# A change to a kernel

A Trainium2 kernel in raw Bass. Each change is traced through the code before it is run; then its result is given, and at the end why.

## The inputs

From the reference program:

~~~python
kernel_name = 'mk_xattn_ffn_d2_seqx_r8_c3dc7c'
~~~

The reference program's inputs, by name, type and shape:

~~~text
x: float32 [8, 128, 512]
ctx_4096: float32 [8, 128, 512]
L0_xattn_Wq: float32 [1536, 512]
L0_xattn_Wk: float32 [384, 512]
L0_xattn_Wv: float32 [384, 512]
L0_xattn_Wo: float32 [512, 1536]
L0_ffn_gate_w: float32 [512, 8]
L0_ffn_up_w: float32 [512, 1024]
L0_ffn_down_w: float32 [1024, 512]
L0_ffn_fc1_w: float32 [512, 256]
L0_ffn_fc2_w: float32 [256, 512]
L0_ffn_expert_w: float32 [256, 256]
L0_ffn_ln_gamma: float32 [512]
L0_ffn_ln_beta: float32 [512]
L1_xattn_Wq: float32 [512, 4096]
L1_xattn_bq: float32 [4096]
L1_xattn_Wkv: float32 [512, 2048]
L1_xattn_bkv: float32 [2048]
L1_xattn_Wo: float32 [4096, 512]
L1_xattn_bo: float32 [512]
L1_ffn_W: float32 [512, 512]
L1_ffn_b: float32 [512]
L1_ffn_A: float32 [512, 32]
L1_ffn_Bmat: float32 [32, 512]
L1_ffn_LiMEs: float32 [8, 32]
~~~

## The kernel

This version passes the check below. Parts that the changes do not touch are left out, as marked.

~~~python
from contextlib import ExitStack
import numpy as np
import concourse.bass as bass
from concourse import mybir
F32 = mybir.dt.float32
F32R = mybir.dt.float32r
ALU = mybir.AluOpType
ACT = mybir.ActivationFunctionType
AX = mybir.AxisListType
RMAX = bass.bass_isa.ReduceOp.max
P = 128
NB = 8
HID = 512
KT = HID // P
TOK = NB * P
HALF = TOK // 2
G = 4
NE = 8
RANK = 32
LN_EPS = 1e-5
class Attention:
    def __init__(self, name, kv_heads, hd, sources, bias, kv0, q0, o0, halves, tail=None):
        self.name, self.kv_heads, self.hd, self.sources, self.bias = name, kv_heads, hd, sources, bias
# ... lines 24 to 26 left out
        self.scale = float(1.0 / np.sqrt(hd))
        self.score_banks = self.keys * G // 512
        self.tiles = 3 if hd == 96 else G
# ... lines 30 to 32 left out
        self.packed = hd == 96
# ... lines 34 to 63 left out
    def order(self, it, last=False):
# ... lines 65 to 69 left out
        before = it - 1 if self.packed and it else 0
# ... lines 71 to 91 left out
    def wait_bank(self, pe, S, it, kind, n, q_drained=-1, last=False, drained=None):
        order = self.order(it, last)
        first = order.index((kind, n))
        for at in range(max(first, 4), first + (self.score_banks if kind == "s" else 1)):
# ... lines 96 to 144 left out
        self.gate_split_lo = sem(f"{prefix}_gate_split_lo")
        self.gate = sem(f"{prefix}_gate")
        self.gate_copied = sem(f"{prefix}_gate_copied")
        self.route_top = sem(f"{prefix}_route_top")
        self.route = sem(f"{prefix}_route")
        self.lin = sem(f"{prefix}_lin")
        self.lin_hi = sem(f"{prefix}_lin_hi")
        self.lin_lo = sem(f"{prefix}_lin_lo")
        self.up = sem(f"{prefix}_up")
        self.relu = sem(f"{prefix}_relu")
        self.sq = sem(f"{prefix}_sq")
        self.h_hi = sem(f"{prefix}_h_hi")
        self.h_lo = sem(f"{prefix}_h_lo")
        self.down = sem(f"{prefix}_down")
        self.added = sem(f"{prefix}_added")
        self.scaled = sem(f"{prefix}_scaled")
        self.x_done = sem(f"{prefix}_x_done")
        self.beta_added = sem(f"{prefix}_beta_added")
class Ffn1Sems:
    def __init__(self, sem, prefix):
        self.z = sem(f"{prefix}_z")
        self.z_evac = sem(f"{prefix}_z_evac")
        self.small = sem(f"{prefix}_small")
        self.dve = sem(f"{prefix}_dve")
        self.allmax = sem(f"{prefix}_allmax")
        self.exp = sem(f"{prefix}_exp")
        self.w = sem(f"{prefix}_w")
        self.wT = sem(f"{prefix}_wT")
        self.wT_evac = sem(f"{prefix}_wT_evac")
        self.pmix = sem(f"{prefix}_pmix")
        self.zp = sem(f"{prefix}_zp")
# ... lines 176 to 181 stand in the diff
        self.H_added = sem(f"{prefix}_H_added")
        self.delta = sem(f"{prefix}_delta")
        self.moved = sem(f"{prefix}_moved")
        self.done = sem(f"{prefix}_done")
        self.moved_done = sem(f"{prefix}_moved_done")
        self.b_added = sem(f"{prefix}_b_added")
def build_program(nc, A, out):
    L0 = Attention("L0", 4, 96, 2, False, kv0=0, q0=0, o0=0, halves=0,
                   tail=[("x", 0), ("x", 1), ("s", 6), ("s", 6), ("s", 7), ("s", 7), ("x", 2), ("x", 3),
                         ("lin", 0), ("lin", 1), ("x", 4), ("x", 5)])
    L1 = Attention("L1", 8, 128, 1, True, kv0=4, q0=7, o0=7, halves=4,
                   tail=[("x", 0), ("s", 6), ("x", 1), ("s", 7), ("x", 2), ("x", 3), ("h", 0), ("x", 4), ("h", 1),
                         ("x", 5), ("z", 0), ("x", 6), ("h", 2), ("x", 7), ("h", 3), ("z", 1)]
                   + [("h", b) for b in range(4, NB)])
    FC1 = L0.kv_heads - 1
    EXPERT = L0.kv_heads
    UP = EXPERT + 1
    FC2 = L0.kv_heads
    DOWN = FC2 + 1
    F1_A = L1.kv0 + L1.kv_heads
    F1_W = L1.q0 + L1.kv_heads
    with ExitStack() as ctx:
        def sb(name, shape, dt=F32, stack=ctx):
            return stack.enter_context(nc.sbuf_tensor(name, shape, dt))
        def sem(name):
            return ctx.enter_context(nc.semaphore(name))
        x = sb("x", [P, NB, HID])
        xT_hi = sb("xT_hi", [P, KT, TOK], F32R)
        xT_lo = sb("xT_lo", [P, KT, TOK], F32R)
        cT_hi = sb("cT_hi", [P, KT, TOK], F32R)
        cT_lo = sb("cT_lo", [P, KT, TOK], F32R)
# ... lines 213 to 222 left out
        ident = sb("ident", [P, P])
# ... lines 224 to 233 left out
        gate_raw = sb("gate_raw", [P, KT, NE])
        gate_hi, gate_lo = sb("gate_hi", [P, KT, NE], F32R), sb("gate_lo", [P, KT, NE], F32R)
        top8 = sb("top8", [P, NB, 8])
        route = sb("route", [P, NB])
        with ExitStack() as st:
            qT = sb("qT", [P, G, TOK], stack=st)
            kT = sb("kT", [P, NB * 2 * P], stack=st)
            vT = sb("vT", [P, 2 * TOK], stack=st)
# ... lines 242 to 246 left out
        with ExitStack() as st:
            h_hi, h_lo = sb("h_hi", [P, KT, TOK], F32R, st), sb("h_lo", [P, KT, TOK], F32R, st)
            acc = sb("acc", [P, NB, HID], stack=st)
            relu = sb("relu", [P, 2, HALF], stack=st)
            gamma = sb("gamma", [P, HID], stack=st)
            h_f = sb("h_f", [P, 2, HALF], stack=st)
            beta = sb("beta", [P, HID], stack=st)
        with ExitStack() as st:
            ZH = RANK + NE
            zT = sb("zT", [ZH, TOK], stack=st)
            zp = sb("zp", [RANK, TOK], stack=st)
            wT = sb("wT", [NE, HALF], stack=st)
            b_raw = sb("b_raw", [3 * RANK, HID], stack=st)
            limes = sb("limes", [NE, RANK], stack=st)
            pick = sb("pick", [ZH, 2 * NE], stack=st)
            z_bias = sb("z_bias", [ZH, 1], stack=st)
            b_bc = sb("b_bc", [P, HID], stack=st)
            moved = sb("moved", [P, 2, HID], stack=st)
            AC = HALF // P
            hd = sb("hd", [P, 2, AC, NE], stack=st)
            absmax = sb("absmax", [P, 2], stack=st)
            allmax = sb("allmax", [P, 2], stack=st)
            lg = [sb(f"lg{i}", [P, AC, NE], stack=st) for i in range(8)]
            row = [sb(f"row{i}", [P, AC], stack=st) for i in range(6)]
            top8b = sb("top8b", [P, AC, 8], stack=st)
            HI, LO, AGAIN = slice(0, RANK), slice(RANK, 2 * RANK), slice(2 * RANK, 3 * RANK)
            b3 = sb("b3", [3 * RANK, HID], F32R, st)
            zp3 = sb("zp3", [3 * RANK, TOK], F32R, st)
        work = ctx.enter_context(nc.psum_tensor("work", [P, 4, 512], F32))
        pt = ctx.enter_context(nc.psum_tensor("pt", [P, 2, 512], F32))
        ov = ctx.enter_context(nc.psum_tensor("ov", [P, 512], F32))
        yb = ctx.enter_context(nc.psum_tensor("yb", [P, 512], F32))
        y2 = [yb, ov]
# ... lines 280 to 285 stand in the diff
            if L.double and b % 2:
                return (pT_hi, pT_lo)[part][:, 1, :].rearrange("p (g q) -> p g q", g=G)
            return (oT_hi, oT_lo)[part][:, :, :]
        ov_heads = ov[:, :].rearrange("p (g q) -> p g q", g=G)
        SPARE = slice(1536, 2048)
        third = 32
        def q_of(L, norm=None):
            return (q0_hi, q0_lo) if L.packed and norm is None else (q_hi, q_lo)
        def o_of(L):
            return (o0_hi, o0_lo) if L.packed else (o_hi, o_lo)
        def k_place(t, rows, u):
            src, half = u // 4, u // 2 % 2
            dst = t[rows, :].rearrange("p (b s k) -> p b s k", b=NB, k=P)
            return dst[:, 4 * half:4 * half + 4, src, :]
        def v3_of(t):
            return (q_raw[:, SPARE], o_raw[:, SPARE], bo_bc[:, :])[t]
        def v3_hi(t, v):
            return v[:, :].rearrange("p (j t c) -> p j t c", t=3, c=third)[:, :, t, :]
        def kv_tiles(t):
            both = t[:, :].rearrange("p (n c) -> p n c", c=P)
            return both[:, :, 0:L0.hd], both[:, :, L0.hd:P]
        def kv_raws():
            return (kv_raw[:, 0:768].rearrange("p (n c) -> p n c", c=L0.hd),
                    kv_raw[:, 768:1024].rearrange("p (n c) -> p n c", c=third))
        def kv_rows(L):
            return P if L.packed else L.hd
        def kv_place(L, u):
            src, half = u // 4, u // 2 % 2
            if u % 2:
                at = src * TOK + half * HALF
                return vT[0:kv_rows(L), at:at + HALF], 1
            dst = kT[0:L.hd, 0:NB * L.keys].rearrange("p (b s k) -> p b s k", b=NB, k=P)
            return dst[:, 4 * half:4 * half + 4, src, :], 0
        def q_parts(L, t, half):
            at = slice(half * HALF, (half + 1) * HALF)
            if L.tiles == G:
                return [((slice(0, L.hd), t, at), slice(0, L.hd))]
            third = L.hd // 3
            return [((slice(0, L.hd), t, at), slice(0, L.hd)),
                    ((slice(third * t, third * (t + 1)), 3, at), slice(L.hd, P))]
        def o_parts(L):
            if L.tiles == G:
                return [((slice(0, L.hd),), (slice(0, L.hd),))]
            third = L.hd // 3
            return [((slice(0, L.hd), slice(0, 3)), (slice(0, L.hd), slice(0, 3)))]\
                + [((slice(L.hd, P), t), (slice(third * t, third * (t + 1)), 3)) for t in range(3)]
        def y_buf(L, b):
            return pt[:, 1, :] if L.double and b % 2 else yb[:, :]
# ... lines 334 to 339 left out
        def x_bank(n, b):
            if n is N[0]:
                return (pt[:, 0, :], pt[:, 1, :], ov[:, :], yb[:, :])[b % 4]
            return pt[:, b % 2, :] if n is N[2] else work[:, n.banks[b], :]
# ... lines 344 to 367 left out
        f1 = Ffn1Sems(sem, "f1")
        block = ctx.enter_context(nc.Block())
        @block.sync
        def _(sp):
# ... lines 372 to 380 left out
            def load_q(it):
                tiles = q_raw[:, 0:1536].rearrange("p (k t c) -> p k t c", k=KT, c=P)
                heads = A["l0_q"][it].rearrange("p (k c) -> p k c", k=KT)
                fourth = heads[:, :, 3 * L0.hd:4 * L0.hd].rearrange("p k (t c) -> p k t c", t=3)
                for k in range(KT):
                    sp.dma_start(tiles[:, k, :, 0:L0.hd], heads[:, k, 0:3 * L0.hd].rearrange("p (t c) -> p t c", t=3))\
                        .then_inc(q_loaded if k == KT - 1 else q_parts_loaded, 16)
                    sp.dma_start(tiles[:, k, :, L0.hd:P], fourth[:, k, :, :]).then_inc(q_parts_loaded, 16)
# ... lines 389 to 392 left out
            sp.dma_start(ident[:, :], A["ident"]).then_inc(const_loaded, 16)
# ... lines 394 to 426 left out
            for dst, src in ((limes, "LiMEs"), (pick, "pick"), (b_bc, "b"), (z_bias, "z_bias")):
                sp.dma_start(dst[:, :], A[src]).then_inc(ffn1_loaded, 16)
            for rows in (HI, LO, AGAIN):
                sp.dma_start(b_raw[rows, :], A["Bmat"]).then_inc(ffn1_loaded, 16)
            for n, b in enumerate(DELTAS[2:5]):
                sp.wait_ge(f1.done, n + 1)
                sp.dma_start(out[b], x[:, b, :]).then_inc(out_stored, 16)
            for n, b in enumerate(DELTAS[:2]):
                sp.wait_ge(f1.moved_done, n + 1)
                sp.dma_start(out[b], x[:, b, :]).then_inc(out_stored, 16)
            for n, b in enumerate(DELTAS[5:]):
# ... lines 438 to 441 left out
        def _(pe):
            def product(dst, pairs, first=True, last=True):
                n = len(pairs)
                for k, ((l_hi, l_lo), (r_hi, r_lo)) in enumerate(pairs):
                    pe.matmul(dst, l_hi, r_hi, start=first and k == 0, stop=False)
                    pe.matmul(dst, l_hi, r_lo, start=False, stop=False)
                    mm = pe.matmul(dst, l_lo, r_hi, start=False, stop=last and k == n - 1)
                return mm
# ... lines 450 to 454 left out
            def project(L, S, it, kind, u, bank_free=None):
# ... lines 456 to 473 left out
                product(work[0:rows, L.bank(it, kind, u), :], list(zip(w, columns(hi, lo, half * HALF, HALF))))\
                    .then_inc(S.proj_done, 1)
            def transpose_v(L, S, it, g):
# ... lines 477 to 482 left out
                for j in range(8):
                    mm = pe.transpose(pt[:, j // 4, j % 4 * P:(j % 4 + 1) * P],
                                      vT[:, (8 * g + j) * P:(8 * g + j + 1) * P], ident[:, :])
                mm.then_inc(S.vt_done, 1)
            def scores(L, S, it, b, norm=None):
# ... lines 488 to 496 left out
                for g in range(G):
                    mm = pe.matmul(dst[:, g, :], qT[0:L.hd, g, b * P:(b + 1) * P],
                                   kT[0:L.hd, b * L.keys:(b + 1) * L.keys] if L.has_v(it) else k3[0:L.hd, b * L.keys:(b + 1) * L.keys],
                                   start=True, stop=True)
                mm.then_inc(S.scores_done, 1)
            def transpose_p(L, S, it, b):
# ... lines 503 to 505 left out
                for c in range(L.sources):
                    for g in range(G):
                        mm = pe.transpose(pt[:, c, g * P:(g + 1) * P],
                                          prob[:, b % 2, g * L.keys + c * P:g * L.keys + (c + 1) * P],
                                          ident[:, :])
                    mm.then_inc(S.pt_done, 1)
            def values(L, S, it, b):
# ... lines 513 to 516 left out
                for c in range(L.sources):
                    pe.wait_ge(S.pt_lo_done, (it * NB + b) * L.sources + (c + 1))
                    at = (c * NB + b) * L.hd
                    mm = product(ov[0:L.hd, :], [((v_hi[:, at:at + L.hd], v_lo[:, at:at + L.hd]),
                                                  (pT_hi[:, c, :], pT_lo[:, c, :]))], c == 0, c == L.sources - 1)
                mm.then_inc(S.pv_done, 1)
            def output(L, S, it, b, tiles=None):
# ... lines 524 to 531 left out
                mm = product(y_buf(L, b), [((o_buf(L, 0, b)[:, g, :], o_buf(L, 1, b)[:, g, :]),
                                            tuple(w[:, g * HID:(g + 1) * HID] for w in o_of(L)))
                                           for g in tiles], tiles[0] == 0, tiles[-1] == L.tiles - 1)
                if tiles[-1] == L.tiles - 1:
                    mm.then_inc(S.y_done, 1)
            def attention_head(L, S, it, norm=None):
                if L.v_groups == 2 and L.has_v(it):
                    transpose_v(L, S, it, 0)
                for i in range(NB + 3):
# ... lines 541 to 575 left out
                    elif L.double and norm is not None:
# ... lines 577 to 580 left out
                        if i < NB + 2:
                            values(L, S, it, i - 2)
                            big_h(i - NB)
# ... lines 584 to 607 left out
            def fc1(half, m):
# ... lines 609 to 611 left out
                product(work[:, 2 * half + m, :], list(zip(weights(kv_hi, kv_lo, 256, m * P, P),
                                                           columns(xT_hi, xT_lo, half * HALF, HALF))))\
                    .then_inc(f0.lin, 1)
            def big_h(b, ks=range(KT)):
                if b == 0:
                    pe.wait_ge(q_lo_done, F1_W + 1)
                if ks[0] == 0:
                    pe.wait_ge(N[3].lo, b + 1)
                    L1.wait_bank(pe, S1, L1.kv_heads - 1, "h", b, last=True, drained=drained_by)
                mm = product(work[:, L1.last_bank["h", b], :],
                             [((xT_hi[:, k, b * P:(b + 1) * P], xT_lo[:, k, b * P:(b + 1) * P]),
                               (q_hi[:, k * HID:(k + 1) * HID], q_lo[:, k * HID:(k + 1) * HID]))
                              for k in ks], ks[0] == 0, b < 4)
                if b < 4:
                    mm.then_inc(f1.H, 1)
# ... lines 627 to 634 left out
            def transpose_x(n, b, bank_free=None):
# ... lines 636 to 640 left out
                for k in range(KT):
                    mm = pe.transpose(x_bank(n, b)[:, k * P:(k + 1) * P], xn_buf(n, b)[:, k * P:(k + 1) * P],
                                      ident[:, :])
                mm.then_inc(n.t, 1)
            def drained(n):
                pe.wait_ge(n.lo, NB)
            def project_context(u, ks, first, last):
                w = weights(kv_hi, kv_lo, 2 * P, u % 2 * P, P)
                c = columns(cT_hi, cT_lo, u // 2 * HALF, HALF)
# ... lines 650 to 677 left out
            def expert(half, tiles=range(2)):
                pe.wait_ge(q_lo_done, EXPERT + 1)
                pe.wait_ge(f0.lin_lo, 4 * half + 2)
                for m in tiles:
                    product(work[:, 2 * half + m, :],
                            [((q_hi[:, k * 256 + m * P:k * 256 + (m + 1) * P],
                               q_lo[:, k * 256 + m * P:k * 256 + (m + 1) * P]),
                              (h_hi[:, k, half * HALF:(half + 1) * HALF], h_lo[:, k, half * HALF:(half + 1) * HALF]))
                             for k in range(2)]).then_inc(f0.lin, 1)
            def gate(half):
                pe.wait_ge(f0.gate_split_lo, 1)
                return product(pt[0:NE, half, :], [((gate_hi[:, k, :], gate_lo[:, k, :]), xt)
                                                   for k, xt in enumerate(columns(xT_hi, xT_lo, half * HALF, HALF))])
# ... lines 691 to 701 left out
            for b in range(NB):
                mm = pe.transpose(pt[:, 0, b * NE:(b + 1) * NE], logitsT[0:NE, b * P:(b + 1) * P], ident[0:NE, 0:NE])
            mm.then_inc(f0.gate, 1)
# ... lines 705 to 713 left out
            def mlp_half(hf):
                pe.wait_ge(q_lo_done, hf + (UP + 1))
                for u in range(8):
# ... lines 717 to 719 left out
                    product(work[:, u % 4, :], list(zip(weights(q_hi, q_lo, HID, m * P, P),
                                                        columns(xT_hi, xT_lo, half * HALF, HALF)))).then_inc(f0.up, 1)
# ... lines 722 to 738 left out
            for u in range(1, 4):
                project(L1, S1, 0, "kv", u, (f0.relu, 16))
            pe.wait_ge(N[2].lo, 4)
            project(L1, S1, 0, "q", 0, evac_of(L1, S1, "kv", 0))
            transpose_pair(N[2], 4)
            project(L1, S1, 0, "q", 1, evac_of(L1, S1, "kv", 1))
            project(L1, S1, 0, "q", 2, evac_of(L1, S1, "kv", 2))
            project(L1, S1, 0, "q", 3, evac_of(L1, S1, "kv", 3))
            transpose_pair(N[2], 6)
            attention(L1, S1, N[3])
            def z_half(half):
                if half == 0:
                    pe.wait_ge(kv_lo_done, F1_A + 1)
                pe.wait_ge(N[3].lo, 4 * half + 4)
                L1.wait_bank(pe, S1, L1.kv_heads - 1, "z", half, last=True, drained=drained_by)
                product(work[0:ZH, L1.last_bank["z", half], :],
                        list(zip(weights(kv_hi, kv_lo, ZH, 0, ZH), columns(xT_hi, xT_lo, half * HALF, HALF))))\
                    .then_inc(f1.z, 1)
            z_half(0)
            early_x(L1, S1, N[3], 6)
            big_h(2)
            early_x(L1, S1, N[3], 7)
            big_h(3)
            z_half(1)
            pe.wait_ge(ffn1_loaded, 7 * 16)
            pe.wait_ge(f1.z_evac, 2)
            pe.wait_ge(S1.y_added, L1.kv_heads * NB)
            small = pt[:, 0, 0:2 * AC * NE].rearrange("p (a c e) -> p a c e", a=2, c=AC)
            for c in range(AC):
                mm = pe.matmul(small[:, :, c, :], zT[:, 2 * P * c + 1:2 * P * (c + 1):2], pick[:, :],
                               start=True, stop=True)
# ... lines 770 to 788 stand in the diff
                    .then_inc(f1.delta, 1)
        @block.scalar
        def _(act):
            def split_hi(hi, raw, start, end, rows, loaded, in_use, at, value):
                act.wait_ge(loaded, at * 16 + 16)
                if in_use is not None:
                    act.wait_ge(in_use, value)
                return act.activation(hi[0:rows, start:end], raw[0:rows, start:end], ACT.Copy)
            def copy_bias(at):
                act.wait_ge(kv_loaded, at * 16 + 16)
                act.activation(bias_now[:, 0:G], kv_raw[:, 1024:1024 + G], ACT.Copy, scale=L1.scale)
                act.activation(bias_now[:, G:G + 2], kv_raw[:, 1024 + G:1030], ACT.Copy).then_inc(bias_copied, 2)
            def evac_part(L, dst, src, col, scale):
                if L.bias:
                    return act.activation(dst, src, ACT.Identity, bias=bias_now[:, col:col + 1], scale=scale)
                return act.activation(dst, src, ACT.Copy, scale=scale)
            def evacuate(L, S, it, *uses):
                for kind, u in uses:
                    if L.by_act(it if L.packed else 0, kind, u):
                        act.wait_ge(S.proj_done, L.projected(it, kind, u))
                        bank = L.bank(it if L.packed else 0, kind, u)
                        if kind == "kv":
                            dst, col = kv_place(L, u)
                            done = evac_part(L, dst, work[0:dst.shape[0], bank, :], G + col, 1.0)
                            if L.packed and u % 2 == 0:
                                done = act.activation(k_place(k3, slice(third * it, third * (it + 1)), u), work[L.hd:P, bank, :], ACT.Copy)
                            done.then_inc(S.act_evac, 1)
                        else:
                            t = u % L.tiles
                            for dst, rows in q_parts(L, t, u // L.tiles):
                                done = evac_part(L, qT[dst], work[rows, bank, :], t, L.scale)
                            done.then_inc(S.act_evac, 1)
            def evac_v(L, S, it, g):
                act.wait_ge(S.vt_done, it * L.v_groups + (g + 1))
                v = pt[:, :, :].rearrange("p a (j d) -> p (a j) d", d=P)
                done = act.activation(v_hi[:, 8 * g * L.hd:8 * (g + 1) * L.hd].rearrange("p (j d) -> p j d", d=L.hd),
                                      v[:, :, 0:L.hd], ACT.Copy)
                if L.packed:
                    done = act.activation(v3_of(it)[:, 8 * third * g:8 * third * (g + 1)]
                                          .rearrange("p (j c) -> p j c", c=third), v[:, :, L.hd:P], ACT.Copy)
                done.then_inc(S.v_hi_done, 1)
            def split_v3(S, it):
                act.wait_ge(S.pv_done, it * NB)
                act.wait_ge(S.v_hi_done, it * L0.v_groups)
                for t in range(3):
                    act.activation(v3_hi(t, v_hi), v3_of(t).rearrange("p (j c) -> p j c", c=third), ACT.Copy)\
                        .then_inc(S.v_hi_done, 1)
            def pT_upper(L, S, it, b):
                for c in range(L.sources):
                    act.wait_ge(S.pt_done, (it * NB + b) * L.sources + (c + 1))
                    act.activation(pT_hi[:, c, :], pt[:, c, :], ACT.Copy).then_inc(S.pt_hi_done, 1)
            def oT_upper(L, S, it, b):
                act.wait_ge(S.pv_done, it * NB + (b + 1))
                for dst, src in o_parts(L):
                    act.activation(o_buf(L, 0, b)[dst], ov_heads[src], ACT.Copy).then_inc(S.o_hi_done, 1)
            def lin_hi(w):
                half, which, m = w // 4, w // 2 % 2, w % 2
                act.wait_ge(f0.lin, w + 1)
                act.activation(h_hi[:, 2 * which + m, half * HALF:(half + 1) * HALF], work[:, 2 * half + m, :], ACT.Copy)\
                    .then_inc(f0.lin_hi, 1)
            def head(L, S, it, norm, next_kv, next_q):
# ... lines 850 to 854 left out
                for i in range(NB + 3):
# ... lines 856 to 873 left out
                    if i < NB:
# ... lines 875 to 877 left out
                        for g in range(G):
                            e = act.activation(prob[:, i % 2, g * L.keys:(g + 1) * L.keys], s[:, g, :], ACT.Exp,
# ... lines 880 to 908 left out
            def split_packed(it):
# ... lines 910 to 912 left out
                act.activation(main, raw_main, ACT.Copy)
                act.wait_ge(kv_third, (it + 1) * KT * 16)
                act.activation(extra, raw_extra, ACT.Copy).then_inc(kv_hi_done, 1)
# ... lines 916 to 944 left out
            def normalise_x(n, b, src, dst=None):
                if n is N[0]:
                    act.wait_ge(n.shift, b + 1)
                else:
                    own = minus_mean[:, b:b + 1]
                    act.wait_ge(n.var, b + 1)
                    act.activation(own, mean_var[:, b, 0:1], ACT.Copy, scale=-1.0).then_inc(n.minus, 1)
                    act.wait_ge(n.rstd, b + 1)
                    act.wait_ge(n.minus, b + 1)
                    act.activation(own, own, ACT.Copy, scale=rstd[:, b:b + 1]).then_inc(n.shift, 1)
# ... lines 955 to 959 left out
                act.activation(dst, src, ACT.Identity, bias=minus_mean[:, b:b + 1], scale=rstd[:, b:b + 1])\
                    .then_inc(n.xn, 1)
            def norm_hi(n, b):
                act.wait_ge(n.t, b + 1)
                act.activation(xT_hi[:, :, b * P:(b + 1) * P], x_bank(n, b).rearrange("p (k t) -> p k t", k=KT),
                               ACT.Copy).then_inc(n.hi, 1)
            split_packed(0)
            for k in range(KT):
                act.wait_ge(c_loaded[k], 16)
                act.activation(cT_hi[:, k, :], qT[:, k, :], ACT.Copy).then_inc(c_hi_done, 1)
            act.wait_ge(const_loaded, 32)
            act.activation(gate_hi[:, :, :], gate_raw[:, :, :], ACT.Copy).then_inc(f0.gate_split_hi, 1)
# ... lines 972 to 996 left out
            def square_hi(hf, u):
                half, m = u // 4, u % 4
                act.wait_ge(f0.sq, hf * 8 + (u + 1))
                act.activation(h_hi[:, m, half * HALF:(half + 1) * HALF], h_f[:, u % 2, :], ACT.Copy)\
# ... lines 1001 to 1016 left out
                normalise_x(NA, b, acc[:, b, :], acc[:, b, :])
            for b in range(3):
                normalise_acc(b)
            normalise_x(N[2], 0, x[:, 0, :])
            normalise_acc(3)
            for b in range(1, 4):
                normalise_x(N[2], b, x[:, b, :])
            normalise_acc(4)
            norm_hi(N[2], 0)
            norm_hi(N[2], 1)
            act.wait_ge(f0.down, 3 * NB)
            evacuate(L1, S1, 0, ("kv", 0))
            norm_hi(N[2], 2)
            norm_hi(N[2], 3)
            normalise_acc(5)
            normalise_acc(6)
            evacuate(L1, S1, 0, ("kv", 2))
            normalise_x(N[2], 4, x[:, 4, :])
            normalise_acc(7)
            normalise_x(N[2], 5, x[:, 5, :])
            norm_hi(N[2], 4)
            norm_hi(N[2], 5)
            evacuate(L1, S1, 0, ("q", 0))
            normalise_x(N[2], 6, x[:, 6, :])
            normalise_x(N[2], 7, x[:, 7, :])
            evacuate(L1, S1, 0, ("q", 2))
            norm_hi(N[2], 6)
            norm_hi(N[2], 7)
            attention(L1, S1, N[3], KT * ZH, 2048, 1024, 2048)
            normalise_x(N[3], NB - 1, x[:, NB - 1, :])
            norm_hi(N[3], 6)
# ... lines 1048 to 1065 stand in the diff
                pool.wait_ge(hi_done, at + 1)
                pool.tensor_tensor(lo[0:rows, 0:n], raw[0:rows, 0:n], hi[0:rows, 0:n].bitcast(F32), ALU.subtract)\
                    .then_inc(done, 1)
            def split_lo_part(lo, raw, hi, start, end, hi_done, at):
                pool.wait_ge(hi_done, at + 1)
                return pool.tensor_tensor(lo[:, start:end], raw[:, start:end], hi[:, start:end].bitcast(F32),
                                          ALU.subtract)
            def normalise(L, S, it, b):
                pool.wait_ge(S.rcp_done, it * NB + (b + 1))
                p = prob[:, b % 2, 0:G * L.keys].rearrange("p (g k) -> p g k", g=G)
                pool.tensor_tensor(p, p, exp_rcp[:, b % 2, :].unsqueeze(2).broadcast_to([P, G, L.keys]), ALU.mult)\
                    .then_inc(S.norm_done, 1)
            def add_b(b):
                pool.wait_ge(ffn1_loaded, 7 * 16)
                pool.wait_ge(N[3].xn, b + 1)
                pool.tensor_tensor(x[:, b, :], x[:, b, :], b_bc[:, :], ALU.add).then_inc(f1.b_added, 1)
            def split_packed(it):
                pool.wait_ge(kv_hi_done, it + 1)
                for lo, hi, src in zip(kv_tiles(kv_lo), kv_tiles(kv_hi), kv_raws()):
                    done = pool.tensor_tensor(lo, src, hi.bitcast(F32), ALU.subtract)
                done.then_inc(kv_lo_done, 1)
            def split_v3(S, it):
                for t in range(3):
                    pool.wait_ge(S.v_hi_done, it * L0.v_groups + (t + 1))
                    done = pool.tensor_tensor(v3_hi(t, v_lo), v3_of(t).rearrange("p (j c) -> p j c", c=third),
                                              v3_hi(t, v_hi).bitcast(F32), ALU.subtract)
                done.then_inc(S.v_lo_done, 1)
            def head(L, S, it, next_kv, next_q, norm=None):
                if not L.has_v(it):
                    split_v3(S, it)
                for b in range(NB):
# ... lines 1097 to 1126 left out
            def rstd_of(n, b):
                at = slice(b, b + 1)
# ... lines 1129 to 1134 left out
            pool.tensor_tensor(cT_lo[:, 2, :], qT[:, 2, :], cT_hi[:, 2, :].bitcast(F32), ALU.subtract)\
# ... lines 1136 to 1142 left out
            pool.tensor_tensor(gate_lo[:, :, :], gate_raw[:, :, :], gate_hi[:, :, :].bitcast(F32), ALU.subtract)\
# ... lines 1144 to 1152 left out
            def mlp_half(hf):
                for u in range(8):
# ... lines 1155 to 1157 left out
                    pool.tensor_tensor(h_f[:, u % 2, :], relu[:, u % 2, :], relu[:, u % 2, :], ALU.mult)\
# ... lines 1159 to 1164 left out
            def scale_acc(b):
                pool.wait_ge(NA.xn, b + 1)
                pool.tensor_tensor(acc[:, b, :], acc[:, b, :], gamma[:, :], ALU.mult).then_inc(f0.scaled, 1)
            def lower_q(k):
                pool.wait_ge(q_hi_done, L1.q0 + 1)
                at = slice(k * HID, (k + 1) * HID)
                return pool.tensor_tensor(q_lo[:, at], q_raw[:, at], q_hi[:, at].bitcast(F32), ALU.subtract)
            rstd_of(NA, 0)
            scale_acc(0)
            rstd_of(NA, 1)
            scale_acc(1)
            rstd_of(NA, 2)
            rstd_of(N[2], 0)
            scale_acc(2)
            rstd_of(NA, 3)
            rstd_of(N[2], 1)
            scale_acc(3)
            rstd_of(N[2], 2)
            lower_q(0)
            rstd_of(N[2], 3)
            lower_q(1)
            rstd_of(NA, 4)
            lower_q(2)
            scale_acc(4)
            lower_q(3).then_inc(q_lo_done, 1)
            for b in range(5, NB):
                rstd_of(NA, b)
                scale_acc(b)
                rstd_of(N[2], b - 1)
            rstd_of(N[2], NB - 1)
            pool.wait_ge(bo_loaded, 16)
            for b in range(NB):
                pool.wait_ge(N[2].xn, b + 1)
                pool.tensor_tensor(x[:, b, :], x[:, b, :], bo_bc[:, :], ALU.add).then_inc(bo_added, 1)
            attention(L1, S1, N[3], KT * ZH, 2048, 1024, 2048)
            for b in range(4, NB):
                add_b(b)
            pool.wait_ge(f1.dve, 1)
            pool.partition_all_reduce(allmax[:, :], absmax[:, :], P, RMAX).then_inc(f1.allmax, 1)
            pool.wait_ge(f1.allmax, 1)
# ... lines 1205 to 1210 stand in the diff
        @block.vector
        def _(dve):
            def evac_part(L, dst, src, col, scale):
                if L.bias:
                    return dve.tensor_scalar(dst, src, scale, bias_now[:, col:col + 1], ALU.mult, ALU.add)
                return dve.tensor_scalar(dst, src, scale, None, ALU.mult)
            def evacuate(L, S, it, *uses):
                for kind, u in uses:
                    if not L.by_act(it if L.packed else 0, kind, u):
                        dve.wait_ge(S.proj_done, L.projected(it, kind, u))
                        bank = L.bank(it if L.packed else 0, kind, u)
                        if kind == "kv":
                            dst, col = kv_place(L, u)
                            done = evac_part(L, dst, work[0:dst.shape[0], bank, :], G + col, 1.0)
                            if L.packed and u % 2 == 0:
                                done = dve.tensor_copy(k_place(k3, slice(third * it, third * (it + 1)), u), work[L.hd:P, bank, :])
                            done.then_inc(S.dve_evac, 1)
                        else:
                            t = u % L.tiles
                            for dst, rows in q_parts(L, t, u // L.tiles):
                                done = evac_part(L, qT[dst], work[rows, bank, :], t, L.scale)
                            done.then_inc(S.dve_evac, 1)
            def evac_v(L, S, it, g):
                dve.wait_ge(S.v_hi_done, it * L.v_groups + (g + 1))
                at = slice(8 * g * L.hd, 8 * (g + 1) * L.hd)
                dve.tensor_tensor(v_lo[:, at].rearrange("p (j d) -> p j d", d=L.hd),
                                  pt[:, :, :].rearrange("p a (j d) -> p (a j) d", d=P)[:, :, 0:L.hd],
                                  v_hi[:, at].bitcast(F32).rearrange("p (j d) -> p j d", d=L.hd),
                                  ALU.subtract).then_inc(S.v_lo_done, 1)
            def add_y(L, S, it, b):
                dve.wait_ge(S.y_done, it * NB + (b + 1))
# ... lines 1242 to 1303 left out
            def lin_lo(w):
                half, which, m = w // 4, w // 2 % 2, w % 2
                dve.wait_ge(f0.lin_hi, w + 1)
                at = (slice(None), 2 * which + m, slice(half * HALF, (half + 1) * HALF))
                dve.tensor_tensor(h_lo[at], work[:, 2 * half + m, :], h_hi[at].bitcast(F32), ALU.subtract)\
                    .then_inc(f0.lin_lo, 1)
            def pT_lower(L, S, it, b):
                for c in range(L.sources):
                    dve.wait_ge(S.pt_hi_done, (it * NB + b) * L.sources + (c + 1))
                    dve.tensor_tensor(pT_lo[:, c, :], pt[:, c, :], pT_hi[:, c, :].bitcast(F32), ALU.subtract)\
                        .then_inc(S.pt_lo_done, 1)
            def oT_lower(L, S, it, b):
                parts = o_parts(L)
                for part in [*range(1, len(parts)), 0]:
                    dve.wait_ge(S.o_hi_done, (it * NB + b) * len(parts) + ((part or len(parts) - 1) + 1))
                    dst, src = parts[part]
                    lower = dve.tensor_tensor(o_buf(L, 1, b)[dst], ov_heads[src],
                                              o_buf(L, 0, b)[dst].bitcast(F32), ALU.subtract)
# ... lines 1322 to 1336 left out
            def shift(n, b):
                dve.wait_ge(n.rstd, b + 1)
                dve.scalar_tensor_tensor(out=minus_mean[:, b:b + 1], in0=mean_var[:, b, 0:1], scalar=-1.0,
                                         in1=rstd[:, b:b + 1], op0=ALU.mult, op1=ALU.mult).then_inc(n.shift, 1)
# ... lines 1341 to 1345 left out
            def norm_lo(n, b):
                dve.wait_ge(n.hi, b + 1)
                dve.tensor_tensor(xT_lo[:, :, b * P:(b + 1) * P], x_bank(n, b).rearrange("p (k t) -> p k t", k=KT),
                                  xT_hi[:, :, b * P:(b + 1) * P].bitcast(F32), ALU.subtract).then_inc(n.lo, 1)
            for k in (0, 1, 3):
                dve.wait_ge(c_hi_done, k + 1)
                dve.tensor_tensor(cT_lo[:, k, :], qT[:, k, :], cT_hi[:, k, :].bitcast(F32), ALU.subtract)\
# ... lines 1353 to 1382 left out
            dve.tensor_copy(logitsT[0:NE, :], pt[0:NE, :, :].rearrange("p a t -> p (a t)")).then_inc(f0.gate_copied, 1)
# ... lines 1384 to 1386 left out
            for b in range(NB):
                dve.max(top8[:, b, :], pt[:, 0, b * NE:(b + 1) * NE]).then_inc(f0.route_top, 1)
# ... lines 1389 to 1391 left out
            for b in range(NB):
                dve.wait_ge(f0.down, b + 1)
                dve.tensor_scalar(acc[:, b, :], y2[b % 2][:, :], route[:, b:b + 1], None, ALU.mult)\
                    .then_inc(f0.added, 1)
            def square_lo(hf, u):
                half, m = u // 4, u % 4
                dve.wait_ge(f0.h_hi, hf * 8 + (u + 1))
                at = (slice(None), m, slice(half * HALF, (half + 1) * HALF))
                dve.tensor_tensor(h_lo[at], h_f[:, u % 2, :], h_hi[at].bitcast(F32), ALU.subtract)\
# ... lines 1401 to 1456 left out
            statistics_x(7)
            norm_lo(N[2], 4)
            norm_lo(N[2], 5)
            evacuate(L1, S1, 0, ("q", 1))
            evacuate(L1, S1, 0, ("q", 3))
            norm_lo(N[2], 6)
            norm_lo(N[2], 7)
            attention(L1, S1, N[3])
            def evac_z(half):
                dve.wait_ge(f1.z, half + 1)
                dve.wait_ge(ffn1_loaded, 7 * 16)
                dve.tensor_scalar(zT[:, half * HALF:(half + 1) * HALF], work[0:ZH, L1.last_bank["z", half], :],
                                  z_bias[:, :], None, ALU.add).then_inc(f1.z_evac, 1)
            evac_z(0)
            norm_lo(N[3], 6)
            add_h(2)
            norm_lo(N[3], 7)
            add_h(3)
            evac_z(1)
            dve.wait_ge(f1.small, 1)
            both = pt[:, 0, 0:2 * AC * NE].rearrange("p (a e) -> p a e", a=2)
            dve.tensor_reduce(absmax[:, :], both, AX.X, ALU.max, apply_absolute_value=True).then_inc(f1.dve, 1)
            dve.tensor_copy(hd[:, :, :, :].rearrange("p a c e -> p (a c e)"), pt[:, 0, 0:2 * AC * NE]).then_inc(f1.dve, 1)
            step = [2]
            def chained(ins):
                ins.then_inc(f1.dve, 1)
                step[0] += 1
                dve.wait_ge(f1.dve, step[0])
            def per_row(r):
                return r[:, :].unsqueeze(2).broadcast_to([P, AC, NE])
# ... lines 1487 to 1500 stand in the diff
            chained(dve.tensor_tensor(lg[6][:, :, :], lg[2][:, :, :], per_row(row[5]), ALU.mult))
            for c in range(AC):
# ... lines 1503 to 1509 stand in the diff
            chained(dve.tensor_tensor(lg[2][:, :, :], lg[1][:, :, :], lg[6][:, :, :], ALU.mult))
            chained(dve.tensor_reduce(row[0][:, :], lg[2][:, :, :], AX.X, ALU.add))
# ... lines 1512 to 1531 stand in the diff
                    dve.wait_ge(f1.H_added, b + 1)
                else:
                    dve.wait_ge(f1.b_added, b + 1)
                dve.tensor_tensor(x[:, b, :], x[:, b, :], delta_bank(b), ALU.add).then_inc(f1.done, 1)
def laid_out(i):
    def tiles(w):
        return w.reshape(-1, P, w.shape[-1]).transpose(1, 0, 2).reshape(P, -1)
    def rows(v):
        return np.broadcast_to(v, (P, v.shape[0]))
    wq, wk, wv, wo = (i[f"L0_xattn_W{n}"] for n in "qkvo")
    per_head = lambda w: w.reshape(4, -1, KT, P).transpose(0, 3, 2, 1)
    wo_heads = wo.reshape(HID, 4, G, 96).transpose(1, 3, 2, 0)
    a = {
        "x": i["x"],
        "ctxT": i["ctx_4096"].reshape(TOK, KT, P).transpose(2, 1, 0),
        "l0_q": per_head(wq).reshape(4, P, -1),
        "l0_kv": np.concatenate([per_head(wk), per_head(wv)], 3).reshape(4, P, -1),
        "l0_o": np.concatenate([wo_heads[:, :, :3], wo_heads[:, :, 3].reshape(4, 3, 32, HID).transpose(0, 2, 1, 3)], 1)
        .reshape(4, P, -1),
        "gate": i["L0_ffn_gate_w"].reshape(KT, P, NE).transpose(1, 0, 2),
        "up": i["L0_ffn_up_w"].reshape(KT, P, 2, HID).transpose(2, 1, 0, 3).reshape(2, P, -1),
        "down": i["L0_ffn_down_w"].reshape(2, 4, P, HID).transpose(0, 2, 1, 3).reshape(2, P, -1),
        "fc1": tiles(i["L0_ffn_fc1_w"]), "expert": tiles(i["L0_ffn_expert_w"]), "fc2": tiles(i["L0_ffn_fc2_w"]),
        "gamma": rows(i["L0_ffn_ln_gamma"]), "beta": rows(i["L0_ffn_ln_beta"]),
    }
    heads = lambda w, n: w.reshape(KT, P, 8, n).transpose(2, 1, 0, 3)
    wkv, bkv = i["L1_xattn_Wkv"], i["L1_xattn_bkv"]
    a["l1_q"] = heads(i["L1_xattn_Wq"], G * P).reshape(8, P, -1)
    w = np.concatenate([heads(wkv[:, :1024], P), heads(wkv[:, 1024:], P)], 3).reshape(8, P, -1)
    bq = i["L1_xattn_bq"].reshape(8, G, P).transpose(0, 2, 1)
# ... lines 1562 to 1566 left out
    z_h = np.concatenate([i["L1_ffn_A"].reshape(KT, P, RANK), i["L1_ffn_W"][:NE].T.reshape(KT, P, NE)], 2)
# ... lines 1568 to 1570 left out
    a["pick"] = np.zeros((RANK + NE, 2 * NE), np.float32)
    a["pick"][RANK:, :NE] = np.eye(NE, dtype=np.float32)
    a["pick"][:RANK, NE:] = i["L1_ffn_LiMEs"].T
    a["z_bias"] = np.zeros((RANK + NE, 1), np.float32)
    a["z_bias"][RANK:, 0] = i["L1_ffn_b"][:NE]
    a["ident"] = np.eye(P, dtype=np.float32)
# ... lines 1577 to 1588 left out
~~~

## The check

Each version is built for the chip and then run in the instruction-level simulator with its race detector on. The run must end, and the outputs must be finite and agree with the reference within bounds. A version can fail by a data race, a semaphore race, a deadlock, NaN or inf, wrong values, a read of memory that it has not written, or a refusal by the build. The simulator fills memory that was never written with NaN and refuses most reads of bytes that still belong to an earlier tile. The race detector takes semaphore waits and drains, with what follows from them, as order. Queue order serves between TensorE's matmuls and transposes, except in the row-tile case below; on another engine it does not order a compute instruction's write after an earlier compute instruction's read, whatever the distance. It also counts as data races, when nothing orders them, two engines on one PSUM bank and 32-partition quadrant, reads included; two matmuls from different row tiles of one tiling mode into one bank and quadrant; and two Pool instructions in which different Q7 cores both read or both write the same 16 partitions, the cores being counted from each operand's start partition. A wait on an engine's compute instruction covers its earlier compute instructions. Most reads of SBUF or PSUM bytes last written under another tensor's name are refused, padding included.

## Change 1, to the kernel above

~~~diff
--- before.py
+++ after.py
@@ -176,6 +176,7 @@
         self.zp_hi = sem(f"{prefix}_zp_hi")
         self.zp_again = sem(f"{prefix}_zp_again")
         self.zp_lo = sem(f"{prefix}_zp_lo")
+        self.zp_lo_pool = sem(f"{prefix}_zp_lo_pool")
         self.b_hi = sem(f"{prefix}_b_hi")
         self.b_lo = sem(f"{prefix}_b_lo")
         self.H = sem(f"{prefix}_H")
@@ -280,6 +281,11 @@
         logitsT = relu[:, :, :].rearrange("p a t -> p (a t)")
         DELTAS = (6, 7, 4, 5, 0, 1, 2, 3)
         BY_DVE = DELTAS[2:]
+        LOGITS, ABOVE = 8, 8 + 3 + 4 + 1
+        def wT_bank(half):
+            return (pt[0:NE, 1, 0:2 * P], ov[0:NE, 0:2 * P])[half]
+        def pmix_bank(half):
+            return (pt[0:RANK, 0, 0:2 * P], yb[0:RANK, 0:2 * P])[half]
         def delta_bank(b):
             return work[:, L1.last_bank["h", b], :] if b >= 4 else (ov[:, :], pt[:, 1, :])[b % 2]
         def o_buf(L, part, b):
@@ -770,19 +776,22 @@
             mm.then_inc(f1.small, 1)
             big_h(4)
             big_h(5)
-            big_h(6, (0, 1))
+            big_h(6)
             pe.wait_ge(f1.w, 1)
-            for c in range(AC):
-                mm = pe.transpose(pt[0:NE, 1, c * P:(c + 1) * P], lg[5][:, c, :], ident[:, :])
-            mm.then_inc(f1.wT, 1)
-            big_h(6, (2, 3))
-            pe.wait_ge(f1.wT_evac, 1)
-            pe.matmul(yb[0:RANK, :], limes[:, :], wT[:, :], start=True, stop=True).then_inc(f1.pmix, 1)
-            big_h(7)
+            for n, half in enumerate((1, 0)):
+                for c in (2 * half, 2 * half + 1):
+                    mm = pe.transpose(wT_bank(half)[:, c % 2 * P:(c % 2 + 1) * P], lg[5][:, c, :], ident[:, :])
+                mm.then_inc(f1.wT, 1)
+            for n, half in enumerate((1, 0)):
+                big_h(7, (n,))
+                pe.wait_ge(f1.wT_evac, n + 1)
+                pe.matmul(pmix_bank(half), limes[:, :], wT[:, half * 2 * P:(half + 1) * 2 * P], start=True, stop=True)\
+                    .then_inc(f1.pmix, 1)
+            big_h(7, (2, 3))
             pe.wait_ge(f1.b_lo, 1)
             for b in DELTAS:
                 pe.wait_ge(f1.zp_again, 1 if b >= 4 else 2)
-                pe.wait_ge(f1.zp_lo, 1 if b >= 4 else 2)
+                pe.wait_ge(f1.zp_lo if b >= 4 else f1.zp_lo_pool, 1)
                 if b in (2, 3):
                     pe.wait_ge(f1.done, BY_DVE.index(b - 2) + 1)
                 pe.matmul(delta_bank(b), zp3[:, b * P:(b + 1) * P], b3[:, :], start=b < 4, stop=True)\
@@ -1048,18 +1057,20 @@
             norm_hi(N[3], 7)
             act.wait_ge(ffn1_loaded, 7 * 16)
             act.activation(b3[:, :], b_raw[:, :], ACT.Copy).then_inc(f1.b_hi, 1)
-            act.wait_ge(f1.dve, 10)
-            act.activation(lg[2][:, :, :], lg[1][:, :, :], ACT.Exp).then_inc(f1.exp, 1)
-            act.wait_ge(f1.dve, 13 + AC + 1)
+            act.wait_ge(f1.dve, LOGITS)
+            act.activation(lg[2][:, :, :], lg[1][:, :, :], ACT.Exp, scale=0.5).then_inc(f1.exp, 1)
+            act.wait_ge(f1.dve, ABOVE)
             act.activation(lg[4][:, :, :], lg[3][:, :, :], ACT.Exp, scale=-2.0).then_inc(f1.exp, 1)
+            def move(n):
+                act.wait_ge(f1.delta, n + 1)
+                act.activation(moved[:, n, :], delta_bank(DELTAS[n]), ACT.Copy).then_inc(f1.moved, 1)
             for n, half in enumerate((1, 0)):
                 act.wait_ge(f1.zp, n + 1)
                 at = slice(half * HALF, (half + 1) * HALF)
                 act.activation(zp3[HI, at], zp[:, at], ACT.Copy).then_inc(f1.zp_hi, 1)
                 act.activation(zp3[AGAIN, at], zp[:, at], ACT.Copy).then_inc(f1.zp_again, 1)
-            for n, b in enumerate(DELTAS[:2]):
-                act.wait_ge(f1.delta, n + 1)
-                act.activation(moved[:, n, :], delta_bank(b), ACT.Copy).then_inc(f1.moved, 1)
+            for n in range(2):
+                move(n)
         @block.gpsimd
         def _(pool):
             def split_lo(lo, raw, hi, n, rows, hi_done, done, at):
@@ -1205,6 +1216,10 @@
             pool.wait_ge(f1.b_hi, 1)
             pool.tensor_tensor(b3[AGAIN, :], b_raw[AGAIN, :], b3[AGAIN, :].bitcast(F32), ALU.subtract)\
                 .then_inc(f1.b_lo, 1)
+            pool.wait_ge(f1.zp_hi, 2)
+            pool.tensor_tensor(zp3[LO, 0:HALF], zp[:, 0:HALF], zp3[HI, 0:HALF].bitcast(F32), ALU.subtract)\
+                .then_inc(f1.zp_lo_pool, 1)
+            pool.wait_ge(f1.zp_lo_pool, 1)
             for n, b in enumerate(DELTAS[:2]):
                 pool.wait_ge(f1.moved, n + 1)
                 pool.tensor_tensor(x[:, b, :], x[:, b, :], moved[:, n, :], ALU.add).then_inc(f1.moved_done, 1)
@@ -1487,14 +1502,12 @@
             dve.wait_ge(f1.allmax, 1)
             chained(dve.tensor_scalar(row[0][:, 0:2], allmax[:, :], 1e-6, None, ALU.max))
             chained(dve.reciprocal(row[1][:, 0:2], row[0][:, 0:2]))
-            chained(dve.tensor_scalar(row[2][:, 0:2], row[1][:, 0:2], 0.5, None, ALU.mult))
-            chained(dve.tensor_scalar(lg[0][:, :, :], hd[:, 0, :, :], row[2][:, 0:1], None, ALU.mult))
-            chained(dve.scalar_tensor_tensor(out=lg[7][:, :, :], in0=hd[:, 1, :, :], scalar=row[2][:, 1:2],
+            chained(dve.tensor_scalar(lg[0][:, :, :], hd[:, 0, :, :], row[1][:, 0:1], None, ALU.mult))
+            chained(dve.scalar_tensor_tensor(out=lg[7][:, :, :], in0=hd[:, 1, :, :], scalar=row[1][:, 1:2],
                                              in1=lg[0][:, :, :], op0=ALU.mult, op1=ALU.add))
             chained(dve.tensor_reduce(row[3][:, :], lg[7][:, :, :], AX.X, ALU.max))
             chained(dve.tensor_tensor(lg[1][:, :, :], lg[7][:, :, :], per_row(row[3]), ALU.subtract))
-            chained(dve.tensor_scalar(lg[1][:, :, :], lg[1][:, :, :], 1.0, None, ALU.mult))
-            assert step[0] == 10
+            assert step[0] == LOGITS
             dve.wait_ge(f1.exp, 1)
             chained(dve.tensor_reduce(row[4][:, :], lg[2][:, :, :], AX.X, ALU.add))
             chained(dve.reciprocal(row[5][:, :], row[4][:, :]))
@@ -1503,7 +1516,7 @@
                 chained(dve.max(top8b[:, c, :], lg[6][:, c, :]))
             chained(dve.tensor_tensor(lg[3][:, :, :], lg[6][:, :, :],
                                       top8b[:, :, 1:2].broadcast_to([P, AC, NE]), ALU.subtract))
-            assert step[0] == 13 + AC + 1
+            assert step[0] == ABOVE
             dve.wait_ge(f1.exp, 2)
             chained(dve.tensor_scalar(lg[0][:, :, :], lg[4][:, :, :], 1.0, None, ALU.add))
             chained(dve.reciprocal(lg[1][:, :, :], lg[0][:, :, :]))
@@ -1512,20 +1525,22 @@
             chained(dve.tensor_scalar(row[1][:, :], row[0][:, :], 1e-9, None, ALU.add))
             chained(dve.reciprocal(row[2][:, :], row[1][:, :]))
             dve.tensor_tensor(lg[5][:, :, :], lg[2][:, :, :], per_row(row[2]), ALU.mult).then_inc(f1.w, 1)
-            dve.wait_ge(f1.wT, 1)
-            dve.tensor_copy(wT[:, :], pt[0:NE, 1, :]).then_inc(f1.wT_evac, 1)
-            dve.wait_ge(f1.pmix, 1)
-            for half in (1, 0):
+            for n, half in enumerate((1, 0)):
+                dve.wait_ge(f1.wT, n + 1)
+                dve.tensor_copy(wT[:, half * 2 * P:(half + 1) * 2 * P], wT_bank(half)).then_inc(f1.wT_evac, 1)
+            def gated(n, half):
                 pairs = slice(half * HALF // 2, (half + 1) * HALF // 2)
                 of_pairs = lambda t: t[0:RANK, :].rearrange("p (a two) -> p a two", two=2)[:, pairs, :]
+                dve.wait_ge(f1.pmix, n + 1)
                 dve.scalar_tensor_tensor(out=of_pairs(zp), in0=of_pairs(zT), scalar=0.5,
-                                         in1=yb[0:RANK, pairs].unsqueeze(2).broadcast_to([RANK, HALF // 2, 2]),
+                                         in1=pmix_bank(half).unsqueeze(2).broadcast_to([RANK, HALF // 2, 2]),
                                          op0=ALU.mult, op1=ALU.mult).then_inc(f1.zp, 1)
-            for n, half in enumerate((1, 0)):
-                dve.wait_ge(f1.zp_hi, n + 1)
-                at = slice(half * HALF, (half + 1) * HALF)
-                dve.tensor_tensor(zp3[LO, at], zp[:, at], zp3[HI, at].bitcast(F32), ALU.subtract)\
-                    .then_inc(f1.zp_lo, 1)
+            gated(0, 1)
+            dve.wait_ge(f1.zp_hi, 1)
+            upper = slice(HALF, TOK)
+            dve.tensor_tensor(zp3[LO, upper], zp[:, upper], zp3[HI, upper].bitcast(F32), ALU.subtract)\
+                .then_inc(f1.zp_lo, 1)
+            gated(1, 0)
             for b in BY_DVE:
                 dve.wait_ge(f1.delta, DELTAS.index(b) + 1)
                 if b < 4:
~~~

### Trace

1. Hunks in order.
   - Semaphores: adds `zp_lo_pool`.
   - Names: adds `LOGITS` (8), `ABOVE` (16), `wT_bank` (half 0: pt bank 1, half 1: ov) and `pmix_bank` (half 0: pt bank 0, half 1: yb).
   - PE: `big_h(6)` runs whole. The mixture transposes and the pmix matmul run per half, order (1, 0). `big_h(7)` is cut into k = 0, 1 and (2, 3). Deltas with b < 4 wait `zp_lo_pool`.
   - ACT: new `f1.dve` thresholds, `scale=0.5` in the first Exp, and `move(n)` as a function.
   - Pool: computes `zp3[LO, 0:HALF]`.
   - DVE, first hunks: two chained steps are removed, row[1] replaces row[2], and the asserts use the new names.
   - DVE, last hunk: per-half wT copies, `gated`, and only the upper zp3 LO.

2. Chain counter. `step = [2]`. The `chained` steps are: max 3, reciprocal 4, lg[0] 5, lg[7] 6, row[3] 7, lg[1] 8. This equals `LOGITS`, so ACT's wait of 8 covers the final lg[1]. Afterwards come row[4] 9, row[5] 10, lg[6] 11, four `dve.max` steps 12 to 15, and lg[3] 16. With AC = 512/128 = 4, `ABOVE` = 16. Both asserts hold.

3. Does dropping the 0.5 alter values? Previously both logit terms carried 0.5 before the maximum. Now the unscaled maximum is subtracted and ACT computes exp(0.5·(l − max)), which is the same quantity up to rounding. Row[1] columns 0:2 are written at step 4 and awaited, then read at steps 5 and 6. The later write of row[1] follows chained waits. The old row[2] scale has no remaining reader; the later row[2] is written afresh by `reciprocal`. The removed copy of lg[1] multiplied by 1.0 only.

4. Transposes. For half 1, c = 2 and 3 go to ov columns 0:128 and 128:256. For half 0, c = 0 and 1 go to pt bank 1, same columns. `lg[5]` is awaited through `f1.w`. DVE copies ov to wT[:, 256:512] after wT ≥ 1, then pt bank 1 to wT[:, 0:256] after wT ≥ 2. That matches the old column c·128 + p. While DVE reads ov, PE may be writing pt bank 1 or a work bank, which are different banks.

5. Are ov, yb and pt free at that time? PE has passed `pe.wait_ge(S1.y_added, L1.kv_heads * NB)`, an increment by DVE at the last output add. A wait on DVE's instruction covers DVE's earlier reads, and `oT_lower` itself waits on `o_hi_done`, which brings in ACT's reads of ov. The `small` data in pt bank 0 is read by the DVE reduce and the hd copy. Both lie before `f1.w` on DVE, so the pmix write to pt bank 0 is ordered after them.

6. pmix. limes [8, 32] against wT [8, 256] gives [32, 256], matching both bank slices. For n = 0 PE waits `wT_evac` ≥ 1, which is the copy of half 1; for n = 1 it waits ≥ 2, the copy of half 0. The order (1, 0) is the same on DVE. Each half uses a distinct bank, so PE's second pmix (pt bank 0) does not meet DVE's read of yb. Both start at row 0 of the array, so no second row tile arises.

7. Does the cut `big_h(7)` still accumulate? The first call has `ks = (0,)`: start is true on k = 0, and the bank waits run there only. `(1,)` and `(2, 3)` pass first false. Last is `b < 4`, false, so the group stays open for the delta with `start=b < 4` false. The interleaved start=True matmuls go to yb and pt bank 0. The Trainium skill's PSUM page confines such a clear to the output's own bank and quadrants, so the open partial sum survives. The h loop completes k = 0, 1, 2, 3 once each.

8. Could the earlier `big_h(7)` wait for something later in the program? Tail order ends h2, x7, h3, z1, h4 to h7. If banks cycle by four, h7 follows z1, whose evacuation PE already awaits with `f1.z_evac` 2. The bank assignment is left out. Even so, the pieces before `f1.w` and `wT_evac` depend on DVE work printed before them (add_h, evac_z), not on pmix or gated results. No cycle is shown.

9. DVE tail. Both wT copies, then `gated(0, 1)` waits pmix 1. PE issues that after wT_evac 1, so it arrives. It writes zp columns 512:1024, zp becomes 1, and ACT writes zp3 HI and AGAIN upper. DVE waits zp_hi 1 and writes LO upper. `gated(1, 0)` waits pmix 2, which PE issues independently of zp_lo. It writes zp 0:512 while ACT may read the upper half; the bytes are disjoint. ACT then waits zp 2. The graph advances. The pair slices 256:512 and 0:256 match [32, 256, 2] broadcasts, with one PSUM input.

10. Pool's new instruction. It waits zp_hi ≥ 2. ACT incremented that after waiting zp ≥ 2, so zp 0:512 and zp3 HI 0:512 are both written and ordered. Output is partitions 32 to 63; both inputs start at partition 0; all are SBUF. Is the partition shift legal on Pool? The check counts cores from each operand's start, so shifted operands are expressible; the Trainium skill does not say that such a form is refused. The old DVE instruction had the same offsets, but on another engine.

11. Does the shift cause a core conflict? By that count cores 0 and 1 read partitions 0:32 and write 32:64. The preceding b3 instruction touches only 64:96. Earlier instructions are behind `pool.wait_ge(f1.allmax, 1)`. The following 128-partition x adds put cores 2 and 3 on 32:64, which would conflict. `pool.wait_ge(f1.zp_lo_pool, 1)` stands between and closes it. The b3 instruction is ordered before the adds because PE awaits `b_lo` before any delta, and `moved` follows delta.

12. Deltas. For b = 6, 7, 4, 5: zp_again 1 (covers ACT's HI) and zp_lo 1 (upper LO). For b = 0 to 3: zp_again 2 and zp_lo_pool 1. One incrementer per semaphore, so no mixed fill. The b = 0 write to ov and the b = 1 write to pt bank 1 follow wT_evac 2. b = 2 waits done BY_DVE.index(0) + 1 = 3, b = 3 waits 4; DVE reaches these after deltas 5 and 6, issued before. Pool's block on zp_hi 2 also delays the moved adds, on which no PE wait here depends.

13. Weighing. Counters, banks, halves and waits agree. The riskiest new access is Pool's partition-shifted write of `zp3[LO, 0:HALF]`: its inputs are closed by `pool.wait_ge(f1.zp_hi, 2)` and its neighbour by the wait on `zp_lo_pool`. Residual doubt lies in a rule on shifted Pool operands and in the unseen bank table. The forecast is a pass.

Verdict before the run: it passes the check (chance of passing: 84 in 100).

### Result

The version passed the check. It also gave the right result on a Trainium2 chip.

## Why change 1 passed

A near version failed with a data race:

~~~text
RaceCondition: Serialization hazard (Pool instruction with Q7 core 0 writing SBUF partitions 32-47 then Pool instruction with Q7 core 2 writing SBUF partitions 32-47): the earlier instruction is Pool instruction #262 and engine Pool is only synchronized with Pool instructions through #261 when the current instruction issues; two Q7 cores both reading, or both writing, the same 16 SBUF partitions at the same time can corrupt data and hang the Pool engine (seen on trn2 hardware). Make the Pool engine wait for the earlier instruction's completion before it issues the current one.
Earlier instruction:
[cut]
~~~

From that version to this one:

~~~diff
--- before.py
+++ after.py
@@ -1220,4 +1220,5 @@
             pool.tensor_tensor(zp3[LO, 0:HALF], zp[:, 0:HALF], zp3[HI, 0:HALF].bitcast(F32), ALU.subtract)\
                 .then_inc(f1.zp_lo_pool, 1)
+            pool.wait_ge(f1.zp_lo_pool, 1)
             for n, b in enumerate(DELTAS[:2]):
                 pool.wait_ge(f1.moved, n + 1)
~~~

The riskiest new access is Pool's `zp3[LO, 0:HALF]` subtraction. It reads from partition 0 and writes from partition 32, so by the count from the start partition core 0 writes 32-47. The next Pool instruction adds into `x[:, b, :]` on all 128 partitions, where core 2 writes 32-47.

Without a wait, nothing puts the first before the second. `pool.wait_ge(f1.moved, n + 1)` comes from the first two deltas, b = 6 and 7, and those wait only for `f1.zp_again` 1, `f1.zp_lo` 1 and `f1.b_lo`, never for `f1.zp_lo_pool`. The line `pool.wait_ge(f1.zp_lo_pool, 1)` after the subtraction closes the gap.

The near version lacks exactly that line. Its message names core 0 then core 2 writing partitions 32-47, with Pool synchronized only through #261. Instruction #262 is likely the subtraction, and the later one an add, since the cut message does not show them. The rule comes from the message: two cores must not both write the same 16 partitions at the same time. The Trainium skill's GPSIMD page adds that consecutive Pool instructions are not a barrier between cores.

The subtraction's inputs are ordered by `pool.wait_ge(f1.zp_hi, 2)`.

The trace in hindsight. Step 11 decided it: cores 0 and 1 write 32:64, the adds put cores 2 and 3 there, and the wait on `zp_lo_pool` stands between. The recount agrees: `LOGITS` 8, `ABOVE` 16, `f1.done` values 3 and 4, pair slices 256:512 and 0:256. Step 10 left open whether Pool accepts the shifted output; the build, the simulator and the chip run settle that for this form. Step 8 rested on a guessed cycle of four banks because the bank table is left out, and step 5 on the left-out increment of `y_added`; the pass shows no fault at either place.

To carry over. When a Pool instruction whose output starts at a non-zero partition is added, count the Q7 cores from each operand's start, and check that Pool waits for its completion before a neighbouring Pool instruction if different cores both read or both write the same 16 partitions in the two.
